# A change to a kernel

A Trainium2 kernel in Tile for eight cores. Each change is traced through the code before it is run; then its result is given, and at the end why.

## The inputs

From the reference program:

~~~python
kernel_name = 'mk_cond_resid_d1_seqx_r2_9e0c90'
_drawn_inputs = setup_float32
def setup_float32(seed: int=0):
    np.random.seed(seed)
    _w = jnp.asarray
    def _rec_inputs():
        import jax
        import jax.numpy as jnp
        _rk = jax.random.key(0)
        x = -0.0003929 + 0.9999 * jax.random.normal(jax.random.fold_in(_rk, 1), (2, 2048, 512), jnp.float32)
        _lenS = 2048 - jax.random.randint(jax.random.fold_in(_rk, 7), (2,), 0, max(1, 2048 // 4) + 1, jnp.int32)
        _lenS2 = 2048 - jax.random.randint(jax.random.fold_in(_rk, 8), (2,), 0, max(1, 2048 // 4) + 1, jnp.int32)
        cond_2048 = 0.00782532 + 1.00527 * jax.random.normal(jax.random.fold_in(_rk, 11), (2, 1024), jnp.float32)
        return (x, cond_2048)
    x, cond_2048 = _rec_inputs()
    def _L0_cond_setup():
        import jax, jax.numpy as jnp
        import numpy as np
        B, S, D_MODEL, D_INNER, D_STATE = (4, 2048, 512, 1024, 16)
        key = jax.random.key(0)
        ks = jax.random.split(key, 12)
        inp = {'x': jax.random.normal(ks[0], (B, S, D_MODEL), jnp.float32), 't_emb': jax.random.normal(ks[1], (B, D_INNER), jnp.float32), 'W_in': jax.random.normal(ks[2], (2 * D_INNER, D_MODEL), jnp.float32) * 0.02, 'W_conv': jax.random.normal(ks[3], (D_INNER, 1, 4), jnp.float32) * 0.1, 'b_conv': jnp.zeros((D_INNER,), jnp.float32), 'ln_g': jnp.ones((D_INNER,), jnp.float32), 'ln_b': jnp.zeros((D_INNER,), jnp.float32), 'W_xproj': jax.random.normal(ks[4], (3 * D_STATE, D_INNER), jnp.float32) * 0.02, 'W_dt': jax.random.normal(ks[5], (D_STATE, D_STATE), jnp.float32) * 0.01, 'b_dt': jax.random.uniform(ks[6], (D_STATE,), jnp.float32) * 0.1, 'A_log': jax.random.normal(ks[7], (D_STATE,), jnp.float32) * 0.1, 'D': jnp.ones((D_INNER,), jnp.float32) * 0.1, 'W_out': jax.random.normal(ks[8], (D_MODEL, D_INNER), jnp.float32) * 0.02}
        return inp
    _L0_cond_all = _L0_cond_setup()
    _L0_cond_in = {k: v for k, v in _L0_cond_all.items() if k in ('W_in', 'W_conv', 'b_conv', 'ln_g', 'ln_b', 'W_xproj', 'W_dt', 'b_dt', 'A_log', 'D', 'W_out')}
    del _L0_cond_all
    return {'x': x, 'cond_2048': cond_2048, 'L0_cond_W_in': _L0_cond_in['W_in'], 'L0_cond_W_conv': _L0_cond_in['W_conv'], 'L0_cond_b_conv': _L0_cond_in['b_conv'], 'L0_cond_ln_g': _L0_cond_in['ln_g'], 'L0_cond_ln_b': _L0_cond_in['ln_b'], 'L0_cond_W_xproj': _L0_cond_in['W_xproj'], 'L0_cond_W_dt': _L0_cond_in['W_dt'], 'L0_cond_b_dt': _L0_cond_in['b_dt'], 'L0_cond_A_log': _L0_cond_in['A_log'], 'L0_cond_D': _L0_cond_in['D'], 'L0_cond_W_out': _L0_cond_in['W_out']}
def setup_float32(seed=0):
    import zlib
    import numpy as np
    out = dict(_drawn_inputs(seed))
    spreads = {'L0_cond_b_conv': (0.0, 0.1),
     'L0_cond_ln_g': (1.0, 0.2),
     'L0_cond_ln_b': (0.0, 0.1),
     'L0_cond_D': (0.10000000149011612, 0.6)}
    factors = {'L0_cond_W_dt': 8.0, 'L0_cond_b_dt': 8.0, 'L0_cond_A_log': 8.0}
    for name, (base, spread) in spreads.items():
        noise = np.random.default_rng([zlib.crc32(name.encode()), seed]).standard_normal(out[name].shape)
        drawn = base * np.exp(spread * noise) if base else spread * noise
        out[name] = jnp.asarray(drawn.astype(out[name].dtype))
    for name, factor in factors.items():
        out[name] = (out[name] * factor).astype(out[name].dtype)
    return out
def setup_inputs():
    return {k: jnp.asarray(v).astype(jnp.bfloat16) for k, v in setup_float32(0).items()}
~~~

## The kernel

This version passes the check below. Parts that the changes do not touch are left out, as marked.

~~~python
import concourse.bass as bass
from concourse import mybir
F32 = mybir.dt.float32
F16 = mybir.dt.float16
BF16 = mybir.dt.bfloat16
OP = mybir.AluOpType
AF = mybir.ActivationFunctionType
AX = mybir.AxisListType
S = 2048
DM = 512
CH = 256
NS = 16
# ... lines 13 to 26 stand in the diff
        "L0_cond_ln_b": (g,),
        "L0_cond_D": (g,),
        "L0_cond_W_xproj": (None, g),
    }
def kernel(tc, ins, outs):
    nc = tc.nc
    V, SC, G, PE, SP = nc.vector, nc.scalar, nc.gpsimd, nc.tensor, nc.sync
    out = outs[0]
# ... lines 35 to 42 stand in the diff
    for tau in range(128):
        tri[tau, tau + 1:] = 1.0
    tri_c = nc.inline_tensor(tri, name="tri_c")
    from contextlib import ExitStack
    es = ExitStack()
    with es:
        cp = es.enter_context(tc.tile_pool(name="const", bufs=1))
        wk = es.enter_context(tc.tile_pool(name="work", bufs=2))
        ps = es.enter_context(tc.tile_pool(name="ps", bufs=2, space=bass.MemoryType.PSUM))
        dr = es.enter_context(tc.tile_pool(name="dram", bufs=1, space=bass.MemoryType.DRAM))
        man = tc.manual_schedule(engines={mybir.EngineType.PE, mybir.EngineType.Activation,
                                          mybir.EngineType.DVE, mybir.EngineType.Pool})
        es.enter_context(man)
        xb = x[bass.ds(bt, 1), :, :]
        fr = {}
        def load_x(g):
            cl = GROUPS[g]
            a = CHUNKS[cl[0]][0]
            b = CHUNKS[cl[-1]][0] + CHUNKS[cl[-1]][1]
            w = b - a
            xtok = wk.tile([128, 4, DM], BF16, name="xtok", tag="xt", bufs=3)
            nf = w // 128
            if nf:
                SP.dma_start(xtok[:, 0:nf, :],
                             xb[:, a:a + nf * 128, :].rearrange("o (n p) d -> p (o n) d", p=128))
            if nf * 128 < w:
# ... lines 69 to 75 stand in the diff
            SP.dma_start(
                win[:, 2 * h:2 * h + 2, :],
                w_in[bass.ds(cg * CH + 1024 * h, CH), :].rearrange("(i p) d -> p i d", p=128))
        load_x(1)
        def vec(eng, name, src, n=2):
            t = cp.tile([128, n], BF16, name=name + "_b")
            eng.dma_start(t[:], src.rearrange("(i p) -> p i", p=128))
            return t
        wcv_b = cp.tile([128, 2, 4], BF16, name="wcv_b")
        SC.dma_start(wcv_b[:], ins["L0_cond_W_conv"][:, 0, :].rearrange("(i p) k -> p i k", p=128))
        cond_b = vec(SC, "cond", ins["cond_2048"][0, :])
        bconv_b = vec(SC, "bconv", ins["L0_cond_b_conv"][:])
        wx = cp.tile([48, CH], BF16, name="wx")
        SC.dma_start(wx[:], ins["L0_cond_W_xproj"][:, :])
# ... lines 90 to 96 left out
        bdt_b = cp.tile([128, 16], BF16, name="bdt_b")
# ... lines 98 to 100 left out
        tri_h = cp.tile([128, 128], F16, name="tri_h")
# ... lines 102 to 110 left out
        eye_b = cp.tile([128, 128], BF16, name="eye_b")
        eye_h = cp.tile([128, 128], F16, name="eye_h")
        ntri = cp.tile([128, 128], F16, name="ntri")
        wcv = cp.tile([128, 2, 4], F32, name="wcv")
        cond = cp.tile([128, 2], F32, name="cond")
# ... lines 116 to 119 left out
        gbrow = cp.tile([128, 2, CH], F16, name="gbrow")
        an = cp.tile([128, 16], F32, name="an")
        cdiag = cp.tile([128, 2, 4, 128], F16, name="cdiag")
        gdiag = cp.tile([128, 2, 2, 128], F16, name="gdiag")
        winT = cp.tile([128, 4, 4, 128], BF16, name="winT")
        R = cp.tile([128, 2, 56], F16, name="R")
        RK = cp.tile([128, 2, 56], F16, name="RK")
        R2 = cp.tile([128, 2, 2], F16, name="R2")
        ones_h = cp.tile([128, 128], F16, name="ones_h")
        mhalf = cp.tile([128, 4], F32, name="mhalf")
        phalf = cp.tile([128, 4], F32, name="phalf")
        zeros = cp.tile([128, 128], F16, name="zeros")
        xr = cp.tile([128, 2, S + 3], F16, name="xr")
# ... lines 133 to 145 stand in the diff
            send.append(cp.tile([128, n * 56], F32, name=f"send{g}"))
            if g < 2:
# ... lines 148 to 157 stand in the diff
        NG, NB = len(GROUPS), len(BLOCKS)
        cc = es.enter_context(tc.collective(
            replica_groups=[list(range(8))],
            shared_outs=recv + [t[:] for t in yrecv] + [t[:, :, :] for t in frecv]
            + [mrecv[c][:, :, :] for c in mrecv],
            sems=NG + 2 * NB + len(mrecv)))
        sems = list(cc.sems)
        def bcast(dst, src, sem, **kw):
            inc = cc.remote_dma_broadcast_einops(dst, src, remote_sem=sem, **kw)
# ... lines 167 to 184 stand in the diff
        V.memset(RK[:], 0.0)
        V.memset(ones_h[:], 1.0)
        V.memset(mhalf[:], -0.5)
        V.memset(phalf[:], 0.5)
        V.memset(R[:, :, 48:49], 1.0)
        V.memset(R2[:, :, 0:1], 1.0)
        V.tensor_copy(eye_b[:], eye_f[:])
        V.tensor_copy(eye_h[:], eye_f[:])
        V.tensor_copy(wcv[:], wcv_b[:])
        V.tensor_copy(cond[:], cond_b[:])
        V.tensor_copy(bconv[:], bconv_b[:])
        for i in range(2):
            for k in range(4):
                V.tensor_scalar(cdiag[:, i, k, :], eye_h[:], wcv[:, i, k:k + 1], None, op0=OP.mult)
        def xT_piece(g, n):
            f = fr[g]
            w = f["w"]
            if n == 0:
                f["xT"] = wk.tile([128, 4, 512], BF16, name="xT", bufs=2)
            wn = min(128, w - n * 128)
# ... lines 205 to 216 stand in the diff
            for k in range(4):
                PE.matmul(pp[:, :f["w"]], winT[:, m, k, :], f["xT"][:, k, :f["w"]], start=k == 0, stop=k == 3)
            return pp
# ... lines 220 to 226 stand in the diff
            SC.activation(sg[:, i, f["a"]:f["b"]], pp[:, :f["w"]], AF.Silu)
        def conv_piece(g, i):
            f = fr[g]
            a, b, w = f["a"], f["b"], f["w"]
            pp = ps.tile([128, 512], F32, name="misc_c", tag="misc")
            for k in range(4):
                PE.matmul(pp[:, :w], cdiag[:, i, k, :], xr[:, i, a + k:b + k], start=k == 0, stop=k == 3)
# ... lines 234 to 240 stand in the diff
            cl = GROUPS[g]
            nb = len(cl)
            n = nb + (2 if g == 0 else 0)
            pst = ps.tile([128, n, 56], F32, name="misc_s", tag="misc")
            for j, c in enumerate(cl):
                t0, T = CHUNKS[c]
                for i in range(2):
                    PE.matmul(pst[:T, j, 0:51], xc[:, i, t0:t0 + T], R[:, i, 0:51], start=i == 0, stop=i == 1)
                for i in range(2):
                    PE.matmul(pst[:T, j, 51:53], x2[:, i, t0 - a:t0 - a + T], R2[:, i, :], start=i == 0, stop=i == 1)
            sv = send[g][:].rearrange("p (n f) -> p n f", f=56)
            if g == 0:
                for q, W in ((0, R), (1, RK)):
                    for i in range(2):
                        PE.matmul(pst[:, nb + q, :], ones_h[:], W[:, i, :], start=i == 0, stop=i == 1)
                SC.activation(sv[:T0, 0, 0:53], pst[:T0, 0, 0:53], AF.Copy)
# ... lines 257 to 263 stand in the diff
                yield
                yield
                yield
            for n in range((fr[g]["w"] + 127) // 128):
                xT_piece(g, n)
                yield
            for i in range(2):
                xr_piece(g, i)
                yield
            for i in range(2):
                conv_piece(g, i)
# ... lines 275 to 296 stand in the diff
                yield
# ... lines 298 to 353 stand in the diff
            pr = ps.tile([128, 4, 128], F32, name="misc_r", tag="misc")
# ... lines 355 to 384 stand in the diff
                v4 = wk.tile([128, 4, 4], F32, name="v4", bufs=2)
                SC.activation(v4[:TC, 0:nb, :], pv[:TC, 0:nb, bass.ds(cg * 4, 4)], AF.Copy)
                d["v4"] = v4
            grp[g] = d
            yield
        chunk = {}
# ... lines 391 to 491 stand in the diff
                    SP.dma_start(wout[:], w_out[:, 128 * r:128 * r + 512].rearrange("(n p) c -> p n c", p=128))
                    yield
                    yield
                    yield
                pt = ps.tile([128, 4, 128], BF16, name="misc_u", tag="misc")
                for k in range(4):
                    PE.transpose(pt[:, k, :], wout[:, k, (r % 4) * 128:(r % 4 + 1) * 128], eye_b[:])
                SC.activation(woutT[:, r, :], pt[:].rearrange("p a b -> p (a b)"), AF.Copy)
                yield
# ... lines 501 to 507 stand in the diff
                    units.append((c, i, u, us, u == 0, u + us == NS))
        NU = len(units)
        phs, pls, pys = {}, {}, {}
        def u_ph(n):
            c, i, u, us, first, last = units[n]
            d = chunk[c]
            T = d["T"]
            ph = ps.tile([128, us, T + 1], F32, name="ph", tag="ph")
            PE.matmul(ph[:], d["xa"][0:T + 2, i * 128:(i + 1) * 128], d["M"][0:T + 2, u:u + us, :], start=True, stop=True)
            SC.activation(d["H"][i][:, u:u + us, 1:], ph[:, :, 1:], AF.Copy)
        def u_pl(n):
# ... lines 519 to 525 stand in the diff
            c, i, u, us, first, last = units[n]
# ... lines 527 to 541 stand in the diff
                G.tensor_tensor(chunk[c + 1]["H"][i][:, :, 0], tmp[:], d["ce"][:, 2, :], op=OP.mult)
        def u_sum(n):
            c, i, u, us, first, last = units[n]
# ... lines 545 to 551 stand in the diff
                          start=False, stop=False)
            py = pys[c, i]
            for s in range(u, u + us):
                PE.matmul(py[:, :T], eye_h[:], d["w"][i][:, s, :], start=False, stop=s == NS - 1)
        def u_out(n):
            c, i, u, us, first, last = units[n]
            if not last:
                return
            t0, T = CHUNKS[c]
            py = pys.pop((c, i))
            for k, (b0, nn) in enumerate(BLOCKS):
                lo, hi = max(b0, t0), min(b0 + nn, t0 + T)
                if lo < hi:
                    V.tensor_tensor(yg[k][:, i, lo - b0:hi - b0], py[:, lo - t0:hi - t0],
                                    sg[:, i, lo:hi], op=OP.mult)
        def run(gen):
            for _ in gen:
                pass
# ... lines 570 to 578 left out
        for i in range(2):
            pt = ps.tile([128, 48], BF16, name="misc_w", tag="misc")
# ... lines 581 to 587 left out
        V.tensor_tensor(R[:, :, 49], lg[:], lg[:], op=OP.mult)
        V.tensor_tensor(R[:, :, 50], lg[:], lb[:], op=OP.mult)
        V.tensor_tensor(RK[:, :, 48], lb[:], lb[:], op=OP.mult)
        V.tensor_tensor(R2[:, :, 1], lg[:], lg[:], op=OP.mult)
# ... lines 592 to 594 left out
        bcast(recv[0], send[0][:], sems[0], repeat="R p f -> S p R f")
        SC.activation(an[:], alog[:], AF.Tanh)
        for i in range(2):
            V.tensor_scalar(gdiag[:, i, 0, :], eye_h[:], lg[:, i:i + 1], None, op0=OP.mult)
            V.tensor_scalar(gdiag[:, i, 1, :], eye_h[:], lgD[:, i:i + 1], None, op0=OP.mult)
        V.tensor_scalar(an[:], an[:], -0.01, None, op0=OP.mult)
# ... lines 601 to 617 stand in the diff
            return tasks[-1]
        def advance(t, most):
            if t[4]:
                return
            if t[3] is not None and not t[3][4]:
                return
            for _ in range(most):
                if next(t[2], t) is t:
                    t[4] = True
# ... lines 627 to 674 stand in the diff
~~~

## The check

Each version is built for the chip and then run in the instruction-level simulator with its race detector on. The run must end, and the outputs must be finite and agree with the reference within bounds. A version can fail by a data race, a semaphore race, a deadlock, NaN or inf, wrong values, a read of memory that it has not written, or a refusal by the build. The simulator fills memory that was never written with NaN and refuses most reads of bytes that still belong to an earlier tile. Tile gives a tile its slot at its first write; tiles of one tag take their slots in the order in which the code first writes them, while other ready work may be reordered; a deadlock over slots is found when the kernel is built.

## Change 1, to the kernel above

~~~diff
--- before.py
+++ after.py
@@ -13,14 +13,16 @@
 TC = 126
 T0 = 32
 BIG = 60000.0
-CHUNKS = [(0, T0)] + [(T0 + TC * i, TC) for i in range(16)]
-GROUPS = [[0, 1], [2, 3, 4], [5, 6, 7, 8], [9, 10, 11, 12], [13, 14, 15, 16]]
+CHUNKS = [(0, T0)] + [(T0 + TC * i, TC) for i in range(15)] + [(1922, 63), (1985, 63)]
+GROUPS = [[0, 1], [2, 3, 4, 5], [6, 7, 8, 9], [10, 11, 12, 13], [14, 15, 16, 17]]
 LOCAL_M = 3
-BLOCKS = [(0, 512), (512, 512), (1024, 512), (1536, 384), (1920, 128)]
+BLOCKS = [(0, 512), (512, 512), (1024, 512), (1536, 448), (1984, 64)]
+W1 = TC + 1
+PH, PL, SUM, OUT = 4, 2, 3, 5
 def input_shard_spec():
-    g = ("core_b", "hbm")
+    g = ("core_a", "core_b")
     return {
-        "cond_2048": ("core_a", g),
+        "cond_2048": ("hbm", g),
         "L0_cond_W_conv": (g, None, None),
         "L0_cond_b_conv": (g,),
         "L0_cond_ln_g": (g,),
@@ -35,8 +37,8 @@
     x = ins["x"]
     w_in, w_out = ins["L0_cond_W_in"], ins["L0_cond_W_out"]
     pid = nc.partition_id()
-    bt = pid // 4
-    cg = pid % 4
+    bt = pid % 2
+    cg = pid // 2
     import numpy as np
     eye = nc.inline_tensor(np.eye(128, dtype=np.float32), name="eye_c")
     tri = np.zeros((128, 128), np.float16)
@@ -69,7 +71,10 @@
                 SP.dma_start(xtok[:w - nf * 128, nf, :], xb[0, a + nf * 128:b, :])
             fr[g] = dict(a=a, b=b, w=w, xtok=xtok)
         eye_f = cp.tile([128, 128], F32, name="eye_f")
-        SC.dma_start(eye_f[:], eye[:, :])
+        SP.dma_start(eye_f[:], eye[:, :])
+        warm = cp.tile([128, 1], F32, name="warm")
+        V.memset(warm[:], 0.0)
+        SC.activation(warm[:], warm[:], AF.Silu)
         load_x(0)
         win = wk.tile([128, 4, DM], BF16, name="win", tag="xt", bufs=3)
         for h in range(2):
@@ -133,13 +138,14 @@
         xc = cp.tile([128, 2, S], F16, name="xc")
         sg = cp.tile([128, 2, S], F16, name="sg")
         yg = [cp.tile([128, 2, n], F16, name=f"yg{k}") for k, (b0, n) in enumerate(BLOCKS)]
-        xaug = [cp.tile([128, 512], F16, name=f"xaug{k}") for k in range(3)]
-        Mt = [cp.tile([128, NS, TC + 1], F16, name=f"Mt{k}") for k in range(2)]
-        M0 = cp.tile([128, NS, T0 + 1], F16, name="M0")
-        ms_t = [cp.tile([128, 4, TC + 1], F16, name=f"msend{k}") for k in range(2)]
+        xaug = [cp.tile([128, 512], F16, name=f"xaug{k}") for k in range(6)]
+        Mt = [cp.tile([128, NS * W1], F16, name=f"Mt{k}") for k in range(3)]
+        ms_t = [cp.tile([128, 4 * W1], F16, name=f"msend{k}") for k in range(2)]
         cols_t = [cp.tile([128, 4, 4, 32], F32, name=f"cols{k}") for k in range(2)]
         q_t = [cp.tile([128, 2, TC + 1], F16, name=f"q{k}") for k in range(2)]
-        K12 = cp.tile([128, 2, 56], F32, name="K12")
+        tot0 = cp.tile([128, 4, 56], F32, name="tot0")
+        K1, K2 = tot0[:, 2, :], tot0[:, 3, :]
+        py_all = ps.tile([128, 4, 128], F32, name="py", bufs=1)
         send, recv = [], []
         for g, cl in enumerate(GROUPS):
             n = len(cl) + (2 if g == 0 else 0)
@@ -148,10 +154,11 @@
                 recv.append(cp.tile([128, 8, n * 56], F32, name=f"recv{g}")[:])
             else:
                 recv.append(nc.dram_tensor(f"recv{g}", [128, 8, n * 56], F32)[:, :, :])
-        yrecv = [cp.tile([128, 8, 2, n // 8], F16, name=f"yrecv{k}") for k, (b0, n) in enumerate(BLOCKS)]
+        yrecv = [cp.tile([128, 2, 8, n // 8 if k < len(BLOCKS) - 1 else n], F16, name=f"yrecv{k}")
+                 for k, (b0, n) in enumerate(BLOCKS)]
         fin = [cp.tile([128, DM], BF16, name=f"fin{k}") for k in range(len(BLOCKS))]
-        frecv = [nc.dram_tensor(f"frecv{k}", [128, 8, DM], BF16) for k in range(len(BLOCKS))]
-        mrecv = {c: nc.dram_tensor(f"mrecv{c}", [128, 8, 4 * (TC + 1)], F16)
+        frecv = [nc.dram_tensor(f"frecv{k}", [128, 8, DM], BF16) for k in range(len(BLOCKS) - 1)]
+        mrecv = {c: nc.dram_tensor(f"mrecv{c}", [128, 8, 4 * (CHUNKS[c][1] + 1)], F16)
                  for c in range(LOCAL_M, len(CHUNKS))}
         woutT = cp.tile([128, 8, DM], F16, name="woutT")
         xres = cp.tile([128, len(BLOCKS), DM], BF16, name="xres")
@@ -167,18 +174,21 @@
             cc.wait_inc(sem, inc, acquire=[dst])
         G.memset(xr[:, :, 0:3], 0.0)
         G.memset(send[0][:], 0.0)
-        for t in ms_t:
-            G.memset(t[:], 0.0)
-        G.memset(send[1][:], 0.0)
+        for t in xaug[0:2]:
+            G.memset(t[:], 1.0)
+        G.memset(zeros[:], 0.0)
         for t in cols_t:
             G.memset(t[:], 0.0)
             G.memset(t[:, 2], 1.0)
         for t in q_t:
             G.memset(t[:, 0, 0:1], BIG)
             G.memset(t[:, 1, 0:1], 0.0)
-        for k in range(2, NG):
+        for k in range(1, NG):
             G.memset(send[k][:], 0.0)
-        G.memset(zeros[:], 0.0)
+        for t in xaug[2:]:
+            G.memset(t[:], 1.0)
+        for t in ms_t:
+            G.memset(t[:], 0.0)
         for t in fin:
             G.memset(t[:], 0.0)
         V.memset(R[:], 0.0)
@@ -205,12 +215,18 @@
             pt = ps.tile([128, 4, 128], BF16, name="misc_x", tag="misc")
             for k in range(4):
                 PE.transpose(pt[:, k, :wn], f["xtok"][:wn, n, k * 128:(k + 1) * 128], eye_b[:wn, :wn])
-            SC.activation(f["xT"][:, :, n * 128:n * 128 + wn], pt[:, :, :wn], AF.Copy)
+            if g == 0 and n == 0:
+                V.tensor_copy(f["xT"][:, :, n * 128:n * 128 + wn], pt[:, :, :wn])
+            else:
+                SC.activation(f["xT"][:, :, n * 128:n * 128 + wn], pt[:, :, :wn], AF.Copy)
         def win_piece(m):
             pt = ps.tile([128, 4, 128], BF16, name="misc_t", tag="misc")
             for k in range(4):
                 PE.transpose(pt[:, k, :], win[:, m, k * 128:(k + 1) * 128], eye_b[:])
-            V.tensor_copy(winT[:, m, :, :], pt[:])
+            if m == 0:
+                V.tensor_copy(winT[:, m, :, :], pt[:])
+            else:
+                SC.activation(winT[:, m, :, :], pt[:], AF.Copy)
         def proj(g, m):
             f = fr[g]
             pp = ps.tile([128, 512], F32, name="misc_p", tag="misc")
@@ -220,7 +236,11 @@
         def xr_piece(g, i):
             f = fr[g]
             pp = proj(g, i)
-            SC.activation(xr[:, i, 3 + f["a"]:3 + f["b"]], pp[:, :f["w"]], AF.Identity, bias=cond[:, i:i + 1])
+            o = xr[:, i, 3 + f["a"]:3 + f["b"]]
+            if g == 0 and i == 1:
+                V.tensor_scalar(o, pp[:, :f["w"]], cond[:, i:i + 1], None, op0=OP.add)
+            else:
+                SC.activation(o, pp[:, :f["w"]], AF.Identity, bias=cond[:, i:i + 1])
         def gate_piece(g, i):
             f = fr[g]
             pp = proj(g, 2 + i)
@@ -234,7 +254,10 @@
             SC.activation(xc[:, i, a:b], pp[:, :w], AF.Silu, bias=bconv[:, i:i + 1])
             if i == 0:
                 f["x2"] = wk.tile([128, 2, 512], F16, name="x2", bufs=1)
-            V.tensor_tensor(f["x2"][:, i, :w], xc[:, i, a:b], xc[:, i, a:b], op=OP.mult)
+            if g == 0:
+                V.tensor_tensor(f["x2"][:, i, :w], xc[:, i, a:b], xc[:, i, a:b], op=OP.mult)
+            else:
+                SC.activation(f["x2"][:, i, :w], xc[:, i, a:b], AF.Square)
         def stat_piece(g):
             f = fr[g]
             a, x2 = f["a"], f["x2"]
@@ -257,7 +280,10 @@
                 SC.activation(sv[:TC, 1, 0:53], pst[:TC, 1, 0:53], AF.Copy)
                 SC.activation(sv[:, nb:, :], pst[:, nb:, :], AF.Copy)
             else:
-                SC.activation(sv[:TC, :, 0:53], pst[:TC, :, 0:53], AF.Copy)
+                k = sum(CHUNKS[c][1] == TC for c in cl)
+                SC.activation(sv[:TC, 0:k, 0:53], pst[:TC, 0:k, 0:53], AF.Copy)
+                if k < nb:
+                    SC.activation(sv[:63, k:, 0:53], pst[:63, k:, 0:53], AF.Copy)
         def front(g):
             if g > 1:
                 load_x(g)
@@ -275,22 +301,24 @@
                 yield
             stat_piece(g)
             yield
+            yield
             bcast(recv[g], send[g][:], sems[g], repeat="R p f -> S p R f")
             yield
-            for i in range(2):
-                gate_piece(g, i)
-                yield
+            if g > 1:
+                for i in range(2):
+                    gate_piece(g, i)
+                    yield
         grp = {}
         def middle(g):
             cl = GROUPS[g]
             nb = len(cl)
             n = nb + (2 if g == 0 else 0)
-            tot = wk.tile([128, n, 56], F32, name="tot", tag=f"tot{n}", bufs=1)
+            tot = tot0 if g == 0 else wk.tile([128, n, 56], F32, name="tot", bufs=1)
             if g < 2:
-                parts = recv[g][:, bass.ds(bt * 4, 4), :]
+                parts = recv[g].rearrange("p (r b) f -> p r b f", b=2)[:, :, bass.ds(bt, 1), :].rearrange("p r b f -> p r (b f)")
             else:
-                pt4 = wk.tile([128, 4, n * 56], F32, name="parts", tag=f"parts{n}", bufs=1)
-                SP.dma_start(pt4[:], recv[g][:, bass.ds(bt * 4, 4), :])
+                pt4 = wk.tile([128, 4, n * 56], F32, name="parts", bufs=1)
+                SP.dma_start(pt4[:].unsqueeze(2), recv[g].rearrange("p (r b) f -> p r b f", b=2)[:, :, bass.ds(bt, 1), :])
                 parts = pt4[:]
                 yield
                 yield
@@ -298,56 +326,59 @@
             V.tensor_reduce(tot[:].rearrange("p n f -> p (n f)"),
                             parts.rearrange("p r f -> p f r"),
                             axis=AX.X, op=OP.add)
-            if g == 0:
-                SC.activation(K12[:], tot[:, nb:, :], AF.Copy)
-            yield
-            st = wk.tile([128, 16, nb], F32, name="st", tag=f"st{nb}", bufs=2)
+            yield
+            st = wk.tile([128, 8, nb], F32, name="st", tag=f"st{nb}", bufs=2)
+            zt = wk.tile([128, nb, 48], F32, name="zt", tag=f"zt{nb}", bufs=1)
             cols = cols_t[g % 2]
             def col(k):
                 return st[:, k, :]
             def tot_c(k):
                 return tot[:, 0:nb, k]
+            def tk(ap):
+                return ap.unsqueeze(2).to_broadcast([128, nb, 48])
+            def kc(ap):
+                return ap.unsqueeze(1).to_broadcast([128, nb, 48])
             nmu = cols[:, 3, 0:nb, 0]
             std = cols[:, 3, 0:nb, 1]
-            MU2, VAR, RSTD, NMR, Q1, Q2, A0, NRM = range(8)
+            MU2, VAR, RSTD, Q1, Q2, A0, NRM = range(7)
             V.tensor_scalar(nmu, tot_c(48), -1.0 / 1024, None, op0=OP.mult)
             V.tensor_tensor(col(MU2), nmu, nmu, op=OP.mult)
             V.scalar_tensor_tensor(col(VAR), tot_c(51), 1.0 / 1024, col(MU2), op0=OP.mult, op1=OP.subtract)
             V.tensor_scalar(col(VAR), col(VAR), 0.0, 1e-5, op0=OP.max, op1=OP.add)
             G.tensor_tensor(col(RSTD), col(VAR), mhalf[:, 0:nb], op=OP.pow)
+            if g == 0:
+                V.tensor_tensor(K2[:, 32:48], K2[:, 32:48], bdt_b[:], op=OP.add)
+            V.tensor_tensor(zt[:], tk(nmu), kc(K1[:, 0:48]), op=OP.mult)
             yield
             V.tensor_tensor(col(Q1), nmu, tot_c(49), op=OP.mult)
+            V.tensor_tensor(zt[:], zt[:], tot[:, 0:nb, 0:48], op=OP.add)
             V.scalar_tensor_tensor(col(Q1), col(Q1), 2.0, tot_c(52), op0=OP.mult, op1=OP.add)
-            V.scalar_tensor_tensor(col(Q1), col(MU2), K12[:, 0, 49:50], col(Q1), op0=OP.mult, op1=OP.add)
-            V.scalar_tensor_tensor(col(Q2), nmu, K12[:, 0, 50:51], tot_c(50), op0=OP.mult, op1=OP.add)
-            if g == 0:
-                V.tensor_tensor(K12[:, 1, 32:48], K12[:, 1, 32:48], bdt_b[:], op=OP.add)
-            yield
+            V.scalar_tensor_tensor(col(Q2), nmu, K1[:, 50:51], tot_c(50), op0=OP.mult, op1=OP.add)
+            V.scalar_tensor_tensor(col(Q1), col(MU2), K1[:, 49:50], col(Q1), op0=OP.mult, op1=OP.add)
+            yield
+            if g > 1:
+                yield
+            V.tensor_tensor(zt[:], zt[:], tk(col(RSTD)), op=OP.mult)
             V.tensor_tensor(col(A0), col(Q1), col(RSTD), op=OP.mult)
+            V.tensor_tensor(cols[:, 0:3, 0:nb, 0:16], zt[:].rearrange("p n (k s) -> p k n s", s=16),
+                            K2[:, 0:48].rearrange("p (k s) -> p k s", s=16).unsqueeze(2)
+                            .to_broadcast([128, 3, nb, 16]), op=OP.add)
             V.scalar_tensor_tensor(col(A0), col(Q2), 2.0, col(A0), op0=OP.mult, op1=OP.add)
+            yield
+            th = wk.tile([128, nb, 16], F32, name="th", tag=f"th{nb}", bufs=1)
+            SC.activation(th[:], cols[:, 2, 0:nb, 0:16], AF.Tanh)
             V.tensor_tensor(col(A0), col(A0), col(RSTD), op=OP.mult)
-            V.tensor_scalar(col(A0), col(A0), K12[:, 1, 48:49], 0.0, op0=OP.add, op1=OP.max)
+            V.tensor_scalar(col(A0), col(A0), K2[:, 48:49], 0.0, op0=OP.add, op1=OP.max)
             V.tensor_scalar(col(A0), col(A0), 1.0, None, op0=OP.min)
             G.tensor_tensor(col(NRM), col(A0), phalf[:, 0:nb], op=OP.pow)
-            V.tensor_tensor(col(NMR), nmu, col(RSTD), op=OP.mult)
             V.tensor_tensor(std, col(VAR), col(RSTD), op=OP.mult)
             yield
-            def k3(ap):
-                return ap.rearrange("p (k s) -> p k s", s=16)
-            for j in range(nb):
-                zj = cols[:, 0:3, j, 0:16]
-                V.scalar_tensor_tensor(zj, k3(K12[:, 0, 0:48]), st[:, NMR, j:j + 1], k3(K12[:, 1, 0:48]),
-                                       op0=OP.mult, op1=OP.add)
-                V.scalar_tensor_tensor(zj, k3(tot[:, j, 0:48]), st[:, RSTD, j:j + 1], zj,
-                                       op0=OP.mult, op1=OP.add)
-                if j % 2:
-                    yield
-            th = wk.tile([128, nb, 16], F32, name="th", tag=f"th{nb}", bufs=1)
-            SC.activation(th[:], cols[:, 2, 0:nb, 0:16], AF.Tanh)
+            if g > 1:
+                yield
             ca = cols[:, 2, 0:nb, 0:16]
             cb = cols[:, 0, 0:nb, 0:16]
+            V.tensor_tensor(ca, th[:], an[:].unsqueeze(1).to_broadcast([128, nb, 16]), op=OP.mult)
             V.tensor_tensor(cb, cb, col(NRM).unsqueeze(2).to_broadcast([128, nb, 16]), op=OP.mult)
-            V.tensor_tensor(ca, th[:], an[:].unsqueeze(1).to_broadcast([128, nb, 16]), op=OP.mult)
             V.tensor_scalar(ca, ca, 1.0, None, op0=OP.add)
             yield
             m = 32 * nb
@@ -355,30 +386,34 @@
             for k in (2, 0, 1, 3):
                 PE.transpose(pr[:m, k, :], cols[:, k, 0:nb, :].rearrange("p n f -> p (n f)"), eye_f[:])
             yield
+            if g > 1:
+                yield
             rows = wk.tile([128, 2, 128], F32, name="rows", bufs=2)
             vr = wk.tile([128, 128], F32, name="vr", bufs=1)
             vh = wk.tile([128, 128], F16, name="vh", bufs=2)
             ms = wk.tile([128, 128], F16, name="ms", bufs=2)
             cph = wk.tile([128, 128], F16, name="cph", bufs=2)
             q = q_t[g % 2]
-            SC.activation(ms[:m, 0:TC], pr[:m, 3, 0:TC], AF.Copy)
             V.tensor_tensor_scan(rows[:m, 0, 0:TC], pr[:m, 2, 0:TC], zeros[:m, 0:TC], 1.0, op0=OP.mult, op1=OP.add)
-            V.tensor_tensor(cph[:m, 0:TC], rows[:m, 0, 0:TC], pr[:m, 1, 0:TC], op=OP.mult)
             V.reciprocal(rows[:m, 1, 0:TC], rows[:m, 0, 0:TC])
             V.scalar_tensor_tensor(vr[:m, 0:TC], rows[:m, 1, 0:TC], -1.0, pr[:m, 0, 0:TC], op0=OP.mult, op1=OP.mult)
+            V.tensor_tensor(cph[:m, 0:TC], rows[:m, 0, 0:TC], pr[:m, 1, 0:TC], op=OP.mult)
             cpd = dr.tile([nb, NS, TC], F16, name=f"cpd{g}")
+            SC.activation(ms[:m, 0:TC], pr[:m, 3, 0:TC], AF.Copy)
             for j, c in enumerate(cl):
                 SP.dma_start(cpd[j, :, :], cph[32 * j:32 * j + 16, 0:TC])
-            SC.activation(q[:m, 0, 1:], rows[:m, 1, 0:TC], AF.Copy, scale=-10.0)
-            SC.activation(q[:m, 1, 1:], rows[:m, 1, 0:TC], AF.Copy, scale=20.0)
             yield
             pv = ps.tile([128, 4, 32], F32, name="misc_v", tag="misc")
             pvf = pv[:].rearrange("p a b -> p (a b)")
             PE.transpose(pvf[:TC, 0:m], vr[:m, 0:TC], eye_f[:m, :m])
+            if g > 1:
+                yield
+            SC.activation(q[:m, 0, 1:], rows[:m, 1, 0:TC], AF.Copy, scale=-10.0)
+            SC.activation(q[:m, 1, 1:], rows[:m, 1, 0:TC], AF.Copy, scale=20.0)
             SC.activation(vh[:m, 0:TC], vr[:m, 0:TC], AF.Copy)
             d = dict(st=st, rows=rows, cph=cph, vh=vh, ms=ms, q=q, cpd=cpd, RSTD=RSTD)
             if cl[0] < LOCAL_M:
-                vc = wk.tile([128, 4, 32], F32, name="vc", bufs=2)
+                vc = wk.tile([128, 4, 32], F16 if g == 0 else F32, name="vc", tag=f"vc{g}", bufs=1)
                 SC.activation(vc[:TC, 0:nb, :], pv[:TC, 0:nb, :], AF.Copy)
                 d["vc"] = vc
             if cl[-1] >= LOCAL_M:
@@ -391,101 +426,131 @@
         def where(c):
             g = next(k for k, cl in enumerate(GROUPS) if c in cl)
             return g, GROUPS[g].index(c)
-        def prep_m(c, eng=None):
+        def view(t, c, k=NS):
+            T = CHUNKS[c][1]
+            return t[:, 0:k * (T + 1)].rearrange("p (s t) -> p s t", s=k)
+        def prep_m(c):
             g, j = where(c)
             t0, T = CHUNKS[c]
             d = grp[g]
+            if g == 0:
+                M = view(Mt[c % 3], c)
+                for eng, a, b in ((V, 0, 16),) if c == 0 else ((V, 0, 8), (G, 8, 16)):
+                    eng.tensor_tensor(M[0:T, a:b, :], tri_h[0:T, 0:T + 1].unsqueeze(1).to_broadcast([T, b - a, T + 1]),
+                                      d["vc"][0:T, j, a:b].unsqueeze(2).to_broadcast([T, b - a, T + 1]), op=OP.mult)
+                return
             if c < LOCAL_M:
-                M = M0 if c == 0 else Mt[c % 2]
+                M = view(Mt[c % 3], c)
                 for s in range(NS):
-                    if eng is V:
-                        V.tensor_scalar(M[0:T, s, :], tri_h[0:T, 0:T + 1], d["vc"][0:T, j, s:s + 1], None, op0=OP.mult)
-                    else:
-                        SC.activation(M[0:T, s, :], tri_h[0:T, 0:T + 1], AF.Copy, scale=d["vc"][0:T, j, s:s + 1])
+                    SC.activation(M[0:T, s, :], tri_h[0:T, 0:T + 1], AF.Copy, scale=d["vc"][0:T, j, s:s + 1])
                     if s % 2:
                         yield
                 return
-            mt = ms_t[c % 2]
+            mt = view(ms_t[c % 2], c, 4)
             for s in range(4):
                 SC.activation(mt[0:T, s, :], tri_h[0:T, 0:T + 1], AF.Copy, scale=d["v4"][0:T, j, s:s + 1])
-                yield
-            bcast(mrecv[c][:, :, :], mt[:].rearrange("p s t -> p (s t)"), sems[NG + 2 * NB + c - LOCAL_M],
+                if s % 2:
+                    yield
+            yield
+            bcast(mrecv[c][:, :, :], ms_t[c % 2][:, 0:4 * (T + 1)], sems[NG + 2 * NB + c - LOCAL_M],
                   repeat="R p f -> S p R f")
+            yield
+            yield
             yield
         def prep(c):
             g, j = where(c)
             t0, T = CHUNKS[c]
             d = grp[g]
             sl = slice(32 * j, 32 * j + 16)
-            cpb = wk.tile([128, NS, T], F16, name="cpb", tag=f"cpb{T}", bufs=2)
-            SP.dma_start(cpb[:], d["cpd"][j, :, 0:T].partition_broadcast(128))
-            M = M0 if c == 0 else Mt[c % 2]
+            cpb = wk.tile([128, NS * TC], F16, name="cpb", bufs=3)
+            cpv = cpb[:, 0:NS * T].rearrange("p (s t) -> p s t", s=NS)
+            SP.dma_start(cpv, d["cpd"][j, :, 0:T].partition_broadcast(128))
+            M = view(Mt[c % 3], c)
             SP.dma_start(M[T:T + 1, :, :], d["q"][sl, 0, 0:T + 1])
             SP.dma_start(M[T + 1:T + 2, :, :], d["q"][sl, 1, 0:T + 1])
             if c >= LOCAL_M:
-                SP.dma_start(M[0:T, :, :].rearrange("p (r s) t -> p r (s t)", r=4),
-                             mrecv[c][0:T, bass.ds(bt * 4, 4), :])
+                SP.dma_start(M[0:T, :, :].rearrange("p (r s) t -> p r (s t)", r=4).unsqueeze(2),
+                             mrecv[c][0:T, :, :].rearrange("p (r b) f -> p r b f", b=2)[:, :, bass.ds(bt, 1), :])
             H = []
             for i in range(2):
-                H.append(wk.tile([128, NS, T + 1], F32, name=f"H{i}", tag=f"H{T}", bufs=4 if T == TC else 2))
+                H.append(view(wk.tile([128, NS * W1], F16, name=f"H{i}", tag="H", bufs=6), c))
                 if c == 0:
                     G.memset(H[i][:, :, 0:1], 0.0)
-            ce = wk.tile([128, 3, NS], F32, name="cend", bufs=2)
-            gs = wk.tile([128, 128], F16, name="gs", bufs=2)
-            xa = xaug[0] if c == 0 else xaug[1 + c % 2]
-            chunk[c] = dict(cpb=cpb, M=M, xa=xa, gs=gs, H=H, T=T, t0=t0, e={}, w={}, ce=ce)
+            ce = wk.tile([128, 3, NS], F32, name="cend", bufs=3)
+            gs = wk.tile([128, 128], F16, name="gs", bufs=3)
+            xa = xaug[0] if c == 0 else (xaug[1 + c % 3] if T == TC else xaug[4 + c % 2])
+            chunk[c] = dict(cpb=cpv, M=M, xa=xa, gs=gs, H=H, T=T, t0=t0, e={}, w={}, ce=ce)
             px = ps.tile([128, 2, CH], F32, name="misc_n", tag="misc")
             PE.matmul(px[:T].rearrange("p a b -> p (a b)"), d["ms"][32 * j:32 * j + 2, 0:T],
                       gbrow[32 * j:32 * j + 2].rearrange("p a b -> p (a b)"), start=True, stop=False)
             for i in range(2):
                 PE.matmul(px[:T, :, i * 128:(i + 1) * 128], xc[:, i, t0:t0 + T], gdiag[:, i, :, :],
                           start=False, stop=i == 1)
+            yield
             SC.activation(xa[0:T, :], px[:T].rearrange("p a b -> p (a b)"), AF.Copy,
                           scale=d["st"][0:T, d["RSTD"], j:j + 1])
-            yield
             pg = ps.tile([128, 128], F32, name="misc_a", tag="misc")
             PE.matmul(pg[:T, :T], d["vh"][sl, 0:T], d["cph"][sl, 0:T], start=True, stop=True)
+            yield
+            if c > 1:
+                yield
             V.tensor_tensor(gs[:T, :T], pg[:T, :T], ntri[:T, 1:T + 1], op=OP.mult)
             yield
-            if c >= LOCAL_M:
-                yield
-                yield
             pc = ps.tile([128, 3, NS], F32, name="misc_e", tag="misc")
             for i in range(2):
                 PE.matmul(pc[:, i, :], xa[0:T, i * 128:(i + 1) * 128], M[0:T, :, T], start=True, stop=True)
             PE.matmul(pc[:, 2, :], d["rows"][sl, 0, T - 1:T].to_broadcast([16, 128]), eye_f[sl, sl],
                       start=True, stop=True)
+            yield
             SC.activation(ce[:], pc[:], AF.Copy)
             yield
         def back(k):
             b0, n = BLOCKS[k]
             q = n // 8
-            bcast(yrecv[k][:], yg[k][:], sems[NG + 2 * k], rearrange="R p i (S t) -> S p R i t")
-            for _ in range(6):
-                yield
-            for b in range(2):
-                po = ps.tile([128, 512], F32, name="misc_o", tag="misc")
-                o = po[64 * b:64 * b + q, :]
-                PE.matmul(o, eye_b[64 * b:64 * b + q, 64 * b:64 * b + q], xres[64 * b:64 * b + q, k, :],
-                          start=True, stop=False)
-                for r in range(4):
-                    for i in range(2):
-                        PE.matmul(o, yrecv[k][:, 4 * b + r, i, :], woutT[:, 2 * r + i, :],
-                                  start=False, stop=r == 3 and i == 1)
-                    if r == 1:
-                        yield
-                SC.activation(fin[k][64 * b:64 * b + q, :], o, AF.Copy)
-                yield
+            bcast(yrecv[k][:], yg[k][:], sems[NG + 2 * k], rearrange="R p i (S t) -> S p i R t")
+            for _ in range(5):
+                yield
+            po = ps.tile([128, 512], F32, name="misc_o", tag="misc")
+            o = po[0:2 * q, :]
+            for r in range(4):
+                for i in range(2):
+                    PE.matmul(o, yrecv[k][:, i, 2 * r:2 * r + 2, :].rearrange("p b t -> p (b t)"), woutT[:, 2 * r + i, :],
+                              start=r == 0 and i == 0, stop=False)
+                if r % 2:
+                    yield
+            PE.matmul(o, eye_b[0:2 * q, 0:2 * q], xres[0:2 * q, k, :], start=False, stop=True)
+            yield
+            SC.activation(fin[k][0:2 * q, :], o, AF.Copy)
+            yield
+            yield
             bcast(frecv[k][:, :, :], fin[k][:], sems[NG + 2 * k + 1], repeat="R p f -> S p R f")
+            for _ in range(4):
+                yield
             for b in range(2):
                 SP.dma_start(out[b, b0:b0 + n, :].rearrange("(r t) f -> t r f", t=q),
-                             frecv[k][64 * b:64 * b + q, :, :])
-            yield
+                             frecv[k][b * q:(b + 1) * q, :, :])
+            yield
+        def back_last():
+            k = NB - 1
+            b0, n = BLOCKS[k]
+            bcast(yrecv[k][:], yg[k][:], sems[NG + 2 * k], repeat="R p i t -> S p i R t")
+            po = ps.tile([128, 512], F32, name="misc_o", tag="misc")
+            PE.matmul(po[:], eye_b[:], xres[:, k, :], start=True, stop=False)
+            for r in range(4):
+                for i in range(2):
+                    PE.matmul(po[:], yrecv[k][:, i, 2 * r:2 * r + 2, :].rearrange("p b t -> p (b t)"),
+                              woutT[:, 2 * r + i, :], start=False, stop=r == 3 and i == 1)
+            SC.activation(fin[k][:], po[:], AF.Copy)
+            SP.dma_start(out[0, b0:b0 + n, :], fin[k][0:n, :])
+            SC.dma_start(out[1, b0:b0 + n, :], fin[k][n:2 * n, :])
         def wout_T():
             for k, (b0, n) in enumerate(BLOCKS):
-                q = n // 8
+                q = n // 8 if k < NB - 1 else n
                 for b in range(2):
-                    SP.dma_start(xres[64 * b:64 * b + q, k, :], x[b, bass.ds(pid * q + b0, q), :])
+                    src = x[b, bass.ds(pid * q + b0, q), :] if k < NB - 1 else x[b, b0:b0 + n, :]
+                    SP.dma_start(xres[b * q:(b + 1) * q, k, :], src)
+                if k % 2:
+                    yield
             for r in range(8):
                 if r % 4 == 0:
                     wout = wk.tile([128, 4, 512], BF16, name="wout", tag="xt", bufs=3)
@@ -501,7 +566,7 @@
         units = []
         first_step = {}
         for c in range(len(CHUNKS)):
-            us = 8 if c == 0 else 4
+            us = 4 if CHUNKS[c][1] == TC else 8
             first_step[c] = len(units)
             for i in range(2):
                 for u in range(0, NS, us):
@@ -519,7 +584,7 @@
             c, i, u, us, first, last = units[n]
             d = chunk[c]
             T = d["T"]
-            pl = ps.tile([128, us, T + 1], F32, name="pl", tag="pl")
+            pl = ps.tile([128, us, T + 1], F32, name="pl", tag="pl", bufs=3)
             PE.matmul(pl[:], d["xa"][0:T + 1, i * 128:(i + 1) * 128], d["M"][0:T + 1, u:u + us, :], start=True, stop=True)
             pls[n] = pl
         def u_scan(n):
@@ -527,15 +592,17 @@
             d = chunk[c]
             T = d["T"]
             if first:
-                d["e"][i] = wk.tile([128, NS, T + 1], F16, name="e", tag=f"e{T}", bufs=2)
-                d["w"][i] = wk.tile([128, NS, T], F16, name="w", tag=f"w{T}", bufs=2)
+                d["e"][i] = view(wk.tile([128, NS * W1], F16, name="e", bufs=2), c)
+                wt = wk.tile([128, NS * TC], F16, name="w", bufs=2)
+                d["w"][i] = wt[:, 0:NS * T].rearrange("p (s t) -> p s t", s=NS)
             e, w = d["e"][i], d["w"][i]
             V.tensor_tensor_scan(
                 e[:, u:u + us, :].rearrange("p a b -> p (a b)"),
                 pls.pop(n)[:].rearrange("p a b -> p (a b)"),
                 d["H"][i][:, u:u + us, :].rearrange("p a b -> p (a b)"),
                 0.0, op0=OP.max, op1=OP.min)
-            G.tensor_tensor(w[:, u:u + us, :], e[:, u:u + us, 1:], d["cpb"][:, u:u + us, :], op=OP.mult)
+            me = V if n == NU - 1 else G
+            me.tensor_tensor(w[:, u:u + us, :], e[:, u:u + us, 1:], d["cpb"][:, u:u + us, :], op=OP.mult)
             if last and c + 1 < len(CHUNKS):
                 tmp = wk.tile([128, NS], F32, name="tmp", bufs=2)
                 G.tensor_tensor(tmp[:], e[:, :, T], d["ce"][:, i, :], op=OP.subtract)
@@ -545,7 +612,7 @@
             d = chunk[c]
             T = d["T"]
             if first:
-                pys[c, i] = ps.tile([128, 128], F32, name="py", tag="py")
+                pys[c, i] = py_all[:, (2 * c + i) % 4, :]
                 py = pys[c, i]
                 PE.matmul(py[:, :T], d["xa"][0:T, i * 128:(i + 1) * 128], d["gs"][:T, :T], start=True, stop=False)
                 PE.matmul(py[:, :T], d["xa"][0:T, CH + i * 128:CH + (i + 1) * 128], eye_h[:T, :T],
@@ -601,17 +668,22 @@
         V.tensor_scalar(ntri[:], tri_h[:], -1.0, None, op0=OP.mult)
         V.tensor_copy(gbrow[:, 0, :], gb_b[:])
         V.tensor_tensor(gbrow[:, 1, :], gb_b[:], d2_b[:], op=OP.mult)
-        for t in xaug:
-            V.memset(t[:], 1.0)
+        f1, m0 = front(1), middle(0)
+        for _ in range(6):
+            next(f1, None)
+        for _ in range(7):
+            next(m0, None)
+            next(f1, None)
+        run(f1)
+        run(m0)
+        run(prep_m(0))
+        p0 = prep(0)
+        next(p0)
+        next(p0)
+        run(prep_m(1))
+        run(p0)
         win_piece(2)
         win_piece(3)
-        run(front(1))
-        gate_piece(0, 0)
-        gate_piece(0, 1)
-        run(middle(0))
-        run(prep_m(0, V))
-        run(prep(0))
-        run(prep_m(1, V))
         tasks = []
         def at(step, rate, gen, after=None):
             tasks.append([step, rate, gen, after, False])
@@ -627,48 +699,55 @@
                     return
         mids, pms, preps = {}, {}, {}
         preps[1] = at(0, 3, prep(1))
-        mids[1] = at(0, 4, middle(1))
-        fr2 = at(1, 1, front(2))
-        pms[2] = at(4, 4, prep_m(2, SC), mids[1])
-        preps[2] = at(6, 2, prep(2), pms[2])
-        at(20, 1, wout_T())
+        mids[1] = at(0, 3, middle(1))
+        def gates(g):
+            for i in range(2):
+                gate_piece(g, i)
+                yield
+        at(2, 1, gates(0))
+        fr2 = at(1, 2, front(2))
+        pms[2] = at(4, 4, prep_m(2), mids[1])
+        preps[2] = at(6, 2, prep(2), mids[1])
+        at(12, 1, gates(1))
+        at(30, 1, wout_T())
         for g in range(2, NG):
-            f = fr2 if g == 2 else at(first_step[GROUPS[g][0]] - 48, 1, front(g))
-            mids[g] = at(first_step[GROUPS[g][0]] - 24, 2, middle(g), f)
+            f = fr2 if g == 2 else at(first_step[GROUPS[g][0]] - 58, 1, front(g))
+            mids[g] = at(first_step[GROUPS[g][0]] - 38, 1, middle(g), f)
         for c in range(3, len(CHUNKS)):
             g = where(c)[0]
-            pms[c] = at(max(7, first_step[c] - 15), 2, prep_m(c), mids[g])
-            preps[c] = at(first_step[c] - 8, 2, prep(c), pms[c])
+            pms[c] = at(max(6, first_step[c] - 22), 2 if c < 6 else 1, prep_m(c), mids[g])
+            preps[c] = at(first_step[c] - 12, 1, prep(c), pms[c])
         sent = 0
-        u_ph(0)
-        u_ph(1)
-        u_pl(0)
-        for n in range(NU + 5):
-            if n + 3 < NU and units[n + 3][0] in preps:
-                t = preps[units[n + 3][0]]
-                while t is not None and not t[4] and units[n + 3][2] == 0 and units[n + 3][1] == 0:
-                    chain = [t]
-                    while chain[-1][3] is not None:
-                        chain.append(chain[-1][3])
-                    for q in reversed(chain):
-                        advance(q, 1000)
-            if n + 2 < NU:
-                u_ph(n + 2)
-            if n + 1 < NU:
-                u_pl(n + 1)
-            if n < NU:
+        def ensure(n):
+            c = units[n][0]
+            chain = [preps.get(c)]
+            while chain[-1] is not None:
+                chain.append(chain[-1][3])
+            if c in pms:
+                chain.append(pms[c])
+            for q in reversed(chain):
+                if q is not None:
+                    advance(q, 1000)
+        for n in range(-PH, NU + OUT):
+            if n + PH < NU:
+                ensure(n + PH)
+                u_ph(n + PH)
+            if 0 <= n + PL < NU:
+                u_pl(n + PL)
+            if 0 <= n < NU:
                 u_scan(n)
-            if 0 <= n - 2 < NU:
-                u_sum(n - 2)
-            if 0 <= n - 4 < NU:
-                u_out(n - 4)
-                c, i, u, us, first, last = units[n - 4]
+            if 0 <= n - SUM < NU:
+                u_sum(n - SUM)
+            if 0 <= n - OUT < NU:
+                u_out(n - OUT)
+                c, i, u, us, first, last = units[n - OUT]
                 if last and i == 1:
-                    while sent < NB and BLOCKS[sent][0] + BLOCKS[sent][1] <= CHUNKS[c][0] + CHUNKS[c][1]:
+                    while sent < NB - 1 and BLOCKS[sent][0] + BLOCKS[sent][1] <= CHUNKS[c][0] + CHUNKS[c][1]:
                         at(n + 1, 1, back(sent))
                         sent += 1
             for t in tasks:
-                if t[0] <= n:
+                if n >= 0 and t[0] <= n:
                     advance(t, t[1])
         for t in tasks:
             advance(t, 1000)
+        back_last()
~~~

### Trace

1. Hunks, in order.
- Chunks and blocks: 18 chunks (last two T=63), last blocks 448 and 64. Stage offsets are PH=4, PL=2, SUM=3, OUT=5.
- Sharding: `bt = pid % 2`, `cg = pid // 2`.
- Buffers: six `xaug`, three flat `Mt`, `tot0` holding K1/K2, one PSUM tile `py_all`; yrecv and mrecv are reshaped, and frecv loses its last tensor.
- Memsets are reordered, and some copies move between ACT and DVE.
- `front`/`middle`: extra yields, `zt` arithmetic, `th` earlier.
- `prep_m`/`prep`: views, tag `H` with 6 slots, and yields between PSUM write and PSUM read.
- `back`/`back_last`: one `po` for both batches, held across yields.
- `pl` gets 3 buffers, and the last scan's multiply goes to V.
- Task steps and rates, `ensure`, and the main loop change.

2. Sharding. The old spec has core_a as the high bit (`pid // 4`) and hbm as the low one. The new batch axis "hbm" gives pid%2, and (core_a, core_b) gives pid//2. Receive views use `(r b)` with `ds(bt,1)`, so rank 2r+b is cg=r. In `back`, `yrecv[k][:, i, 2*r:2*r+2, :]` with `woutT[:, 2*r+i, :]` matches. Block 3: q=56, rows 0..111, xres rows b*56. These agree.

3. Ones rows. c=0 uses xaug[0]; T=126 uses 1..3; c=16 and 17 use 4 and 5. The two G memset loops cover 0:2 and 2:, so rows T and T+1 hold 1.0 before `u_pl`/`u_ph` read them. M row T comes from q, whose column 0 is BIG=60000, inside fp16.

4. K1/K2. `tot0` has n=4 entries with nb=2, so indices 2 and 3 are K. The bdt addition to K2 precedes its first use on V. z = rstd*(tot + nmu*K1) + K2, as before.

5. PSUM size. misc 2, ph 2, pl 3, py 1 make exactly 8 banks. `[128,8,64]` F32 is 2048 bytes and `[128,4,127]` is 2032; both fit a bank.

6. Do groups sharing `py_all` clear each other? The Trainium skill's PSUM page says `first_mm` clears bits over the whole bank but not data. Unit order finishes (c,i) before (c,i+1) starts, so a finished sum keeps its data. V's read at n-5 is serialised against PE writes in the same bank of one tensor. The slice repeats only after four groups.

7. Misc slots: two, and several generators now keep a misc tile across a yield. Is there ever a third first write while both are held, with the releases behind it? Real step numbers are needed. Units: c=0 has 4, T=126 chunks 8, so first_step[c] = 4+8(c-1): c=4 is 28, c=6 is 44, c=10 is 76.

8. Front 2: `at(1, 2, front(2))`. Its resumptions: load and three yields (1-3), xT 4-7, xr 8-9, conv 10-11, stat 12, blank 13, bcast 14, gates 15-16, end 17. At two per step from step 1, it ends at step 9.

9. Middle 2 follows fr2 in the task list, so it starts in step 9 (44-38=6 is already past), one resumption per step. Resumptions: DMA and three yields 1-3, reduce 4, st 5, Q1 6, blank 7, zt 8, th 9, blank 10, ca 11, `pr` transposes 12, blank 13, scan and `ms` copy 14. Thus `pr` is written in step 20 and last read in step 22, by V and by `SC.activation(ms[:m, 0:TC], pr[:m, 3, 0:TC], AF.Copy)`.

10. Prep 4 starts at 28-12=16. pms[4] began at 6 with rate 2 and seven resumptions, done by 9. Steps: 16 px; 17 xa and pg; 18 blank; 19 gs (pg released); 20 `pc` matmuls; 21 `SC.activation(ce[:], pc[:], AF.Copy)`. So `pc` is held from step 20 to 21.

11. Front 3 starts at 76-58=18, rate 1: 18 load, 19 and 20 blank, 21 `xT_piece(3, 0)`. It first-writes `misc_x` on PE; as g is 3, the copy out is `SC.activation(f["xT"]...)`.

12. Task list order: mids[2], front(3), mids[3], front(4), mids[4], then pms[3], preps[3], pms[4], preps[4]. In step 20, mid2 writes `pr` and then preps[4] writes `pc`: both misc slots are taken. In step 21, front(3) comes before preps[4], so `misc_x` asks for a slot before `ce` has been emitted.

13. Can a later release still free it? PE stops at the `misc_x` transposes. ACT is under `tc.manual_schedule`, which lists Activation, so it is taken in the order written, and its next task instruction is the xT copy, needing those transposes. `ce`, which frees `pc`, is behind that copy. The `ms` read, without which `pr` is not free, is on ACT in step 22, further behind. V cannot release `pr` alone. The circle is: misc_x waits for pc or pr; both wait for ACT; ACT waits for misc_x.

14. Does `ensure` move anything earlier? In step 20 it concerns unit 24 (c=3) and in step 21 unit 25 (c=3); preps[3] ended about step 15. preps[4] is forced only in step 24. wout_T begins at 30 and gates(1) at 12-13, so neither matters here. A shift of mid2 or prep 4 by one step would still leave front(3) pieces in 21-24 meeting `pr`, `pv` and `pc`.

15. For comparison, step 49: `pr` of mid3 is written while po (46-49) and px (48-49) are held. mid3 puts no ACT work before the xa copy, so px frees and that circle does not close. In the old code, px, pg and pc were read in the resumption that wrote them, so only pr and po stayed across a yield.

16. `back_last` takes its po after all tasks finish; the sums there match in shape and order.

17. Weighing. Values, sharding and memory trace clean. The step 21 circle depends only on written order and the two misc slots, so it is certain if the listed engines keep written order, and it should appear as a slot deadlock at build. The remaining doubt is whether the manual schedule lets ACT take `ce` early. The forecast is a deadlock.

Verdict before the run: it deadlocks (chance of passing: 14 in 100).

### Result

The version deadlocked.

~~~text
concourse.bass_interp.DeadlockException: Deadlock detected!
Tile misc_x_1189 (needed by I-1190, InstMatmult from kernel.py::217) is waiting for a slot of tag 'misc' of pool 'ps' (bufs=2); all of that tag's slots are held by misc_e_1173, misc_r_1168.
Tile cpb_1478 (needed by I-1479, InstDMACopy from kernel.py::467) is waiting for a slot of tag 'cpb' (without tag= or offset=, a tile's tag is its name) of pool 'work' (bufs=3); all of that tag's slots are held by cpb_1086, cpb_1277, cpb_935.
If the tiles on a line above must be live at the same time, raise bufs= for their tag or give some of them another tag.
Core 0, ins I-1191, InstMatmult from kernel.py::217 deadlocked waiting for instruction I-1190, InstMatmult from kernel.py::217 to start in instruction I-1191
Core 0, ins I-1192, InstMatmult from kernel.py::217 deadlocked waiting for instruction I-1191, InstMatmult from kernel.py::217 to start in instruction I-1192
Core 0, ins I-1194, InstActivation from kernel.py::221 deadlocked waiting for instruction I-1190, InstMatmult from kernel.py::217 to complete in instruction I-1194
Core 0, ins I-1194, InstActivation from kernel.py::221 deadlocked waiting for instruction I-1192, InstMatmult from kernel.py::217 to complete in instruction I-1194
Core 0, ins I-1194, InstActivation from kernel.py::221 deadlocked waiting for instruction I-1193, InstMatmult 
~~~

## Trying a fix

Steps 12 and 13 of the trace found this fault: `misc_x_1189` waits for 'misc' (bufs=2), held by `misc_e_1173` (`pc`) and `misc_r_1168` (`pr`). The `cpb_1478` line is a consequence. A repair must emit the reads of `pr`, `pv`, `px`, `pg`, `pc` before any yield; only `po` may stay held.

~~~diff
--- before.py
+++ after.py
@@ -382,11 +382,11 @@
             V.tensor_scalar(ca, ca, 1.0, None, op0=OP.add)
             yield
+            yield
+            if g > 1:
+                yield
             m = 32 * nb
             pr = ps.tile([128, 4, 128], F32, name="misc_r", tag="misc")
             for k in (2, 0, 1, 3):
                 PE.transpose(pr[:m, k, :], cols[:, k, 0:nb, :].rearrange("p n f -> p (n f)"), eye_f[:])
-            yield
-            if g > 1:
-                yield
             rows = wk.tile([128, 2, 128], F32, name="rows", bufs=2)
             vr = wk.tile([128, 128], F32, name="vr", bufs=1)
@@ -404,9 +404,9 @@
                 SP.dma_start(cpd[j, :, :], cph[32 * j:32 * j + 16, 0:TC])
             yield
+            if g > 1:
+                yield
             pv = ps.tile([128, 4, 32], F32, name="misc_v", tag="misc")
             pvf = pv[:].rearrange("p a b -> p (a b)")
             PE.transpose(pvf[:TC, 0:m], vr[:m, 0:TC], eye_f[:m, :m])
-            if g > 1:
-                yield
             SC.activation(q[:m, 0, 1:], rows[:m, 1, 0:TC], AF.Copy, scale=-10.0)
             SC.activation(q[:m, 1, 1:], rows[:m, 1, 0:TC], AF.Copy, scale=20.0)
@@ -487,13 +487,14 @@
                 PE.matmul(px[:T, :, i * 128:(i + 1) * 128], xc[:, i, t0:t0 + T], gdiag[:, i, :, :],
                           start=False, stop=i == 1)
-            yield
             SC.activation(xa[0:T, :], px[:T].rearrange("p a b -> p (a b)"), AF.Copy,
                           scale=d["st"][0:T, d["RSTD"], j:j + 1])
+            yield
+            yield
+            if c > 1:
+                yield
             pg = ps.tile([128, 128], F32, name="misc_a", tag="misc")
             PE.matmul(pg[:T, :T], d["vh"][sl, 0:T], d["cph"][sl, 0:T], start=True, stop=True)
-            yield
-            if c > 1:
-                yield
             V.tensor_tensor(gs[:T, :T], pg[:T, :T], ntri[:T, 1:T + 1], op=OP.mult)
+            yield
             yield
             pc = ps.tile([128, 3, NS], F32, name="misc_e", tag="misc")
@@ -502,5 +503,4 @@
             PE.matmul(pc[:, 2, :], d["rows"][sl, 0, T - 1:T].to_broadcast([16, 128]), eye_f[sl, sl],
                       start=True, stop=True)
-            yield
             SC.activation(ce[:], pc[:], AF.Copy)
             yield
~~~

Each misc tile of `middle` and `prep` is now written and read in one resumption, and the number of resumptions stays the same. The `back` tasks start at steps 41, 73, 105 and 133 and do not overlap, so one slot is always free for the other tasks. No space is added. The remaining risk is a race or wrong values that the deadlock hid, for example in `py_all` or the reshaped receives. Chance of passing: 77 in 100.

The patched version passed the check.

The run confirms that the circle is gone and that no second fault followed; the patched version was not run on a chip. The patch cures the fault but gives up the gap between PSUM write and read for five tiles. `po` still keeps a `misc` slot across yields. "must emit the reads of `pr`, `pv`, `px`, `pg`, `pc`" is too strong: for this circle, early reads of `pr` or of `pc` suffice. No hunk was tested alone.

## Why change 1 failed

The rule comes from the code and the message: with two `misc` slots and engines kept in written order by `tc.manual_schedule`, the build deadlocks when a third first write holds up, itself or through what waits on it, the reads that would free each of the two tiles held. Standing ahead of such reads in the code is not enough, as step 15's `px` shows: its read on ACT is not behind anything that waits for the new tile.

The kernel before the change kept `pr` across a yield too, but read `pc` in the resumption that wrote it, so the pair never formed.

On a chip. The build stops while the instructions are being ordered, so no program exists and nothing reaches a chip.

On a chip. The build stops while the instructions are being ordered, so no program exists and nothing reaches a chip.

The trace in hindsight. The forecast was right. Steps 9 to 13 decided it, and their step numbers recount correctly.

Step 14 is false in "A shift of mid2 or prep 4 by one step would still leave front(3) pieces in 21-24 meeting `pr`, `pv` and `pc`". Recounted (not run): of these shifts, only `middle(2)` one step later keeps the circle. One step earlier emits the `pr` reads before `misc_x` in step 21. `prep(4)` one step earlier emits `ce` in step 20, and one step later writes `pc` after `misc_x`.

The result settles step 17's doubt: ACT does not take `ce` ahead of the blocked copy.

To carry over. When a change to interleaved generators puts a yield between a PSUM write and its read, list for each step which tiles of that tag are held. Check whether a third first write makes an in-order engine wait ahead of the reads that would free them.
